# A change to a kernel

A Trainium2 kernel in raw Bass. Each change is traced through the code before it is run; then its result is given, and at the end why.

## The inputs

From the reference program:

~~~python
kernel_name = 'mk_conv_preact_d4_conv_nchw384_r4_98ae3f'
~~~

The reference program's inputs, by name, type and shape:

~~~text
x: float32 [16, 96, 16, 16]
L0_conv_row_a_logit: float32 [16]
L0_conv_row_U: float32 [16, 8]
L0_conv_row_V: float32 [16, 8]
L0_conv_row_Win: float32 [16, 96]
L0_conv_row_bin: float32 [16]
L0_conv_row_Wg: float32 [16, 96]
L0_conv_row_bg: float32 [16]
L0_conv_row_Wout: float32 [96, 16]
L0_conv_row_bout: float32 [96]
L0_conv_row_Wskip: float32 [96, 96]
L0_conv_row_bskip: float32 [96]
L0_conv_col_a_logit: float32 [16]
L0_conv_col_U: float32 [16, 8]
L0_conv_col_V: float32 [16, 8]
L0_conv_col_Win: float32 [16, 96]
L0_conv_col_bin: float32 [16]
L0_conv_col_Wg: float32 [16, 96]
L0_conv_col_bg: float32 [16]
L0_conv_col_Wout: float32 [96, 16]
L0_conv_col_bout: float32 [96]
L0_conv_col_Wskip: float32 [96, 96]
L0_conv_col_bskip: float32 [96]
L0_conv_g1_w: float32 [16, 96]
L0_conv_g1_b: float32 [16]
L0_conv_g2_w: float32 [96, 16]
L0_conv_g2_b: float32 [96]
L0_conv_norm_w: float32 [96]
L0_conv_norm_b: float32 [96]
L1_conv_conv_w: float32 [96, 192]
L1_conv_conv_b: float32 [96]
L1_conv_bn_gamma: float32 [96]
L1_conv_bn_beta: float32 [96]
L1_conv_bn_mean: float32 [96]
L1_conv_bn_var: float32 [96]
L2_conv_weight_coord: float32 [1, 4, 2]
L2_conv_radius: float32 [1, 4, 1, 1]
L2_conv_weights: float32 [1, 96, 4]
L3_conv_fft_filter: float32 [96, 8, 5]
L3_conv_w_in: float32 [96, 96]
L3_conv_w_dw: float32 [96, 1, 3, 3]
L3_conv_w_out: float32 [96, 48]
~~~

## The kernel

This version passes the check below. Parts that the changes do not touch are left out, as marked.

~~~python
import numpy as np
import concourse.bass as bass
from concourse import mybir
from contextlib import ExitStack
B, C, H, W = 16, 96, 16, 16
S, R, GR = 16, 8, 16
NP = 2
PAIRS = B // NP
PIX = H * W
N = NP * PIX
HALF = PIX // 2
LN = H * NP
K2, PAD2, NPT = 11, 5, 4
P8 = 8
NF = P8 * (P8 // 2 + 1)
HID2 = C // 2
MID = 64
CP = MID + HID2
HP = H + 2
ROWS = NP * HP - 2
WIN = 3 * P8
BIG = 1e30
GN_EPS, LN_EPS, BN_EPS = 1e-5, 1e-6, 1e-5
STEPS = PAIRS + 3
FILL = 4
SETUP_DVE_A, SETUP_DVE_STRIP, SETUP_DVE_GN1, SETUP_DVE_ALL = 3, 14, 15, 38
def active(step):
    return (step < PAIRS, 1 <= step < PAIRS + 1, 2 <= step < PAIRS + 2, 3 <= step < STEPS, 3 <= step < STEPS)
def gn_range(step):
    on = [b for b, there in enumerate(active(step)[:3]) if there]
    return (on[0], on[-1] + 1) if on else None
def weight_layout():
    cols, at = {}, 0
    for name, n in [("proj", 112), ("group", C), ("ones", C), ("g1", GR), ("nw", 1), ("nb", 1), ("g1b", 1),
                    ("bin", 1), ("bg", 1), ("alog", 1), ("vt", 32), ("ut", 32), ("id32", 32), ("g2", C), ("g2b", 1),
                    ("skr", C), ("skc", C), ("halfid", C), ("dlhs", C), ("dbias", 4),
                    ("w1", C), ("w2", C), ("cb", 1), ("gamma", 1), ("beta", 1), ("mean", 1), ("var", 1),
                    ("wc", 2 * NPT), ("rad", NPT), ("dx", W), ("bigx", W), ("dy", WIN), ("oney", WIN), ("wb", NPT * C),
                    ("win3", C), ("wout3", C), ("wdw", 9), ("filt", C), ("expand", 128), ("dft", 128), ("idft", 128),
                    ("ident", 128), ("mhalf", 16)]:
        cols[name] = (at, n)
        at += n
    return cols, at
def shape_constants():
    c = {}
    c["group"] = np.kron(np.eye(32), np.ones((3, 3))) / 6.0
    c["ones"] = np.full((C, C), 1.0 / C)
    c["halfid"] = 0.5 * np.eye(C)
    c["id32"] = np.eye(32)
    c["ident"] = np.eye(128)
    c["mhalf"] = np.full((128, 16), -0.5)
    yl, xi = np.divmod(np.arange(128), W)
    xo, q = np.arange(W), np.arange(-P8, 2 * P8)
    dx, dy = xi[:, None] - xo[None], yl[:, None] - q[None]
    c["dx"], c["dy"] = dx / PAD2, dy / PAD2
    c["bigx"] = np.where(np.abs(dx) <= PAD2, 0.0, BIG)
    c["oney"] = np.where(np.abs(dy) <= PAD2, 1.0, 1.0 - BIG)
    y, x = np.mgrid[0:P8, 0:P8]
    basis, expand = [], []
    for kx in range(P8 // 2 + 1):
        for ky in range(P8):
            own = np.zeros(NF)
            if kx in (0, P8 // 2):
                if ky > P8 // 2:
                    continue
                own[ky * 5 + kx] += 0.5
                own[(P8 - ky) % P8 * 5 + kx] += 0.5
            else:
                own[ky * 5 + kx] = 1.0
            angle = 2 * np.pi * (ky * y + kx * x) / P8
            if kx in (0, P8 // 2) and ky in (0, P8 // 2):
                basis.append(np.cos(angle) / P8)
                expand.append(own)
            else:
                basis += [np.sqrt(2) / P8 * np.cos(angle), np.sqrt(2) / P8 * np.sin(angle)]
                expand += [own, own]
    basis = np.array(basis)
    dft = np.zeros((P8, 2, P8, 2, 64))
    for b in range(2):
        dft[:, b, :, b, :] = basis.transpose(1, 2, 0)
    c["dft"] = dft.reshape(128, 128)
    c["idft"] = c["dft"].T
    c["expand"] = np.tile(np.array(expand).T, (1, 2))
    return c
def build(nc, x, wts, out):
    F32 = mybir.dt.float32
    ALU = mybir.AluOpType
    ACT = mybir.ActivationFunctionType
    AX = mybir.AxisListType
    cols, NW = weight_layout()
    ctx = ExitStack()
    with ctx:
        def sb(name, shape):
            return ctx.enter_context(nc.sbuf_tensor(name, shape, F32))
        def sem(name):
            return ctx.enter_context(nc.semaphore(name))
        wt = sb("weights", [128, NW])
        def w(name, p0=0, p1=128):
            at, n = cols[name]
            return wt[p0:p1, at:at + n]
        x0, x1, x2, x3 = (sb(f"x{i}", [C, N]) for i in range(4))
        x2_late, x_out, x0v0 = sb("x2_late", [C, N]), sb("x_out", [C, N]), sb("x0v0", [C, N])
        v_hs = sb("v_hs", [128, N])
        v0 = v_hs[0:C, :]
        v1, v2, v3 = (sb(f"v{i}", [C, N]) for i in range(1, 4))
        xs, vs = [x0, x1, x2, x3], [v0, v1, v2, v3]
        stats = sb("stats", [C, 4, NP, 6])
        halves = sb("halves", [C, 4, NP, 2])
        squares = sb("squares", [C, 4, NP, 2])
        moments = sb("moments", [C, 2, 4, NP])
        msq = sb("msq", [C, 4, NP])
        gvar = sb("gvar", [C, 4, NP])
        rstd = sb("rstd", [C, 4, NP])
        v0sq = sb("v0sq", [C, N])
        tanh_g, u_half = sb("tanh_g", [32, N]), sb("u_half", [32, N])
        mean_sq, ln_var, ln_rstd = sb("mean_sq", [GR, N]), sb("ln_var", [GR, N]), sb("ln_rstd", [GR, N])
        gu_col = sb("gu_col", [32, N])
        gu_row = sb("gu_row", [32, N])
        seq = sb("seq", [128, 2, 2, LN])
        hs = sb("hs", [128, 4 * LN])
        hs_row = sb("hs_row", [128, N])
        h_in, h1 = sb("h_in", [GR, N]), sb("h1", [GR, N])
        tanh_gate, d_half, gated = sb("tanh_gate", [C, N]), sb("d_half", [C, N]), sb("gated", [C, N])
        max_v1, max_v2, max_h, max_all = (sb(f"max{i}", [C, N]) for i in range(4))
        gelu1 = sb("gelu1", [C, N])
        bumps = sb("bumps", [128, NPT, WIN, W])
        xw = sb("xw", [128, NPT, 2, NP, C])
        y_pix = sb("y_pix", [128, 2, NP, C])
        t_pix = sb("t_pix", [128, 2 * NP, C])
        filt = sb("filt_spec", [128, C])
        spec = sb("spec", [128, 2 * NP, CP])
        tpad = sb("tpad", [CP, NP, HP, HP])
        conv = sb("conv", [CP, ROWS, W])
        gelu3, prod3 = sb("gelu3", [CP, N]), sb("prod3", [CP, N])
        gn1, hbias = sb("gn1", [C, GR]), sb("hbias", [GR, 1])
        dlhs = w("dlhs")
        dsum, dbias = sb("dsum", [C, C]), sb("dbias_half", [C, 1])
        w12, bnv, bnr, bns, bnd, bnb = sb("w12", [C, C]), *(sb(f"bn{i}", [C, 1]) for i in range(5))
        sig_a = sb("sig_a", [32, 2])
        pw_a, pw_b = sb("pw_a", [32, 15, 32]), sb("pw_b", [32, 8, 32])
        strip = sb("strip", [32, 31, S])
# ... lines 142 to 145 left out
        ayd, ay = sb("ayd", [128, NPT, WIN]), sb("ay", [128, NPT, WIN])
        axa, aya = sb("axa", [128, NPT, W]), sb("aya", [128, NPT, WIN])
        graw = sb("graw", [128, NPT, WIN, W])
        bank = [ctx.enter_context(nc.psum_tensor(f"bank{i}", [128, 512], F32)) for i in range(8)]
        p_gn = bank[0]
        p_proj, p_d = bank[1], bank[1]
        p_ssq, p_toep = bank[2], bank[2]
        p_l1, p_gate = bank[3], bank[3]
        p_conv, p_xt = bank[4], bank[4]
        p_back, p_spec = bank[5], bank[5]
        p_t, p_inv = bank[6], bank[6]
        p_out = bank[7]
        names = """weights_in x_loaded gn_stats gn_sq gn_e2 gn_group gn_moments gn_msq gn_var gn_rstd v_ready
        gn3_stats gn3_sq gn3_e2 gn3_group gn3_moments gn3_msq gn3_var gn3_rstd v3_ready
        proj_done v0sq_done ssq_done proj_read gu_done gu_row_done seq_loaded toep_done hs_read hs_loaded hs_ready
        ln_var_done ln_rstd_done h_in_done h1_done gate_done tanh_gate_done d_done d_read gated_done x0v0_done x1_done
        vert1_done vert2_done horiz_done max_done l1_done gelu1_done x2_done x2_late_done
        xt_done xw_done conv2_done y_pix_done back_done x3_done
        t_done t_pix_done spec_done spec_ready inv_done tpad_done tap_done gelu3_done prod3_done out_done x_out_done stored
        setup_pe setup_dve setup_act setup_pool lines_loaded toep_ready""".split()
        s = {n: sem(n) for n in names}
        def after(eng, name, count):
            if not isinstance(count, int) or count > 0:
                eng.wait_ge(s[name], count)
        def img(t, p0=0, p1=None):
            return t[p0:p1, :].rearrange("p (i h w) -> p i h w", i=NP, h=H)
        block = ctx.enter_context(nc.Block())
        @block.sync
        def _(sp):
            sp.dma_start(wt[:, :], wts).then_inc(s["weights_in"], 16)
            sp.dma_start(x0[:, :], x[:, 0:N]).then_inc(s["x_loaded"], 16)
            after(sp, "setup_dve", SETUP_DVE_STRIP)
# ... lines 178 to 183 left out
            def step(k, first):
# ... lines 185 to 191 left out
                if l0:
# ... lines 193 to 207 left out
                    for i in range(NP):
                        at = 2 * LN + i * 2 * W
                        sp.dma_start(back[:, i, :, :], hs[:, at:at + 2 * W]).then_inc(s["hs_loaded"], 16)
                if l3:
                    after(sp, "x_out_done", done3)
# ... lines 213 to 221 left out
        def _(pe):
            mm = nc.tensor.matmul
            pe.wait_ge(s["weights_in"], 16)
            mm(bank[0][0:32, 0:32], w("vt", 0, 16), w("ut", 0, 16), start=True, stop=True).then_inc(s["setup_pe"], 1)
            mm(bank[1][0:32, 0:32], w("ut", 0, 16), w("vt", 0, 16), start=True, stop=True).then_inc(s["setup_pe"], 1)
            for r, k in enumerate((1, 2, 4, 8)):
                n = min(k, 15 - k)
                after(pe, "setup_dve", SETUP_DVE_A + 2 * r)
                mm(bank[0][0:32, 0:n * 32], pw_b[:, k - 1, :], pw_a[:, 0:n, :], start=True, stop=True
                   ).then_inc(s["setup_pe"], 1)
                if k < 8:
                    mm(bank[1][0:32, 0:k * 32], pw_a[:, k - 1, :], pw_b[:, 0:k, :], start=True, stop=True
                       ).then_inc(s["setup_pe"], 1)
            after(pe, "setup_dve", SETUP_DVE_GN1)
            mm(bank[2][0:C, 0:GR], w("ones", 0, C), gn1[:, :], start=True, stop=True).then_inc(s["setup_pe"], 1)
            mm(bank[3][0:GR, 0:1], w("g1", 0, C), w("nb", 0, C), start=True, stop=True).then_inc(s["setup_pe"], 1)
            mm(bank[4][:, 0:C], w("expand", 0, NF), w("filt", 0, NF), start=True, stop=True).then_inc(s["setup_pe"], 1)
            after(pe, "setup_dve", SETUP_DVE_ALL)
            after(pe, "setup_pool", 3)
            def step(k, first):
                l0, l1, l2a, l2b, l3 = active(first)
                gn = gn_range(first)
                if l2b:
# ... lines 245 to 259 left out
                if l2b:
                    after(pe, "spec_ready", k - 3)
                    after(pe, "y_pix_done", k - 2)
                    for i in range(NP):
                        for co in range(2):
                            at = i * PIX + co * HALF
                            last = nc.tensor.transpose(p_back[0:C, at:at + HALF], y_pix[:, co, i, :], w("ident"))
                    last.then_inc(s["back_done"], 1)
                if l3:
                    after(pe, "gn_moments", k + 1 if gn else PAIRS + 2)
                    after(pe, "gn3_e2", k - 2)
                    gn_product(3, 4, "gn3_group")
                if l0:
                    j = k
                    after(pe, "v_ready", k + 1)
                    after(pe, "d_read", j)
                    mm(p_proj[0:112, :], w("proj", 0, C), v0, start=True, stop=True).then_inc(s["proj_done"], 1)
                    after(pe, "v0sq_done", j + 1)
                    after(pe, "hs_read", j)
                    mm(p_ssq[0:GR, :], w("ones", 0, C)[:, 0:GR], v0sq[:, :], start=True, stop=True
                       ).then_inc(s["ssq_done"], 1)
                if l2a:
                    after(pe, "v_ready", k + 1)
                    if l2b:
                        after(pe, "y_pix_done", k - 2)
                    for ci in range(2):
                        for i in range(NP):
                            at = i * PIX + ci * HALF
                            o = (ci * NP + i) * C
                            last = nc.tensor.transpose(p_xt[:, o:o + C], v2[:, at:at + HALF], w("ident", 0, C)[:, 0:C])
                    last.then_inc(s["xt_done"], 1)
                if l3:
# ... lines 292 to 298 left out
                if l1:
                    j = k - 1
                    after(pe, "v_ready", k + 1)
                    after(pe, "tanh_gate_done", j + 1)
                    mm(p_l1[0:C, :], w12[:, :], v1[:, :], start=True, stop=False)
                    after(pe, "max_done", j + 1)
                    mm(p_l1[0:C, :], w("w2", 0, C), max_all[:, :], start=False, stop=True).then_inc(s["l1_done"], 1)
                if l0:
                    j = k
                    if first == 0:
                        pe.wait_ge(s["toep_ready"], 1)
                    after(pe, "seq_loaded", 32 * (j + 1))
                    after(pe, "ln_var_done", j + 1)
                    for m in range(2):
                        for mo in range(2):
                            for ci in range(2):
                                lhs = toep[:, m, ci, mo * 128:(mo + 1) * 128]
                                if m == 0:
                                    dst = p_toep[:, mo * LN:(mo + 1) * LN]
                                else:
                                    dst = p_toep[:, 2 * LN:4 * LN].rearrange("p (i a w) -> p a i w", i=NP, a=2)[:, mo]
                                last = mm(dst, lhs, seq[:, m, ci, :], start=ci == 0, stop=ci == 1)
                    last.then_inc(s["toep_done"], 1)
                if l3:
                    j = k - 3
                    after(pe, "t_pix_done", j + 1)
                    after(pe, "x3_done", j + 1)
                    mm(p_spec[:, 0:2 * NP * C], w("dft"), t_pix[:, :, :].rearrange("p a b -> p (a b)"),
                       start=True, stop=True).then_inc(s["spec_done"], 1)
                    after(pe, "spec_ready", j + 1)
                    for c in range(2 * NP):
                        last = mm(p_inv[0:CP, c * HALF:(c + 1) * HALF], spec[:, c, :], w("idft"), start=True, stop=True)
                    last.then_inc(s["inv_done"], 1)
                if l0:
                    j = k
                    after(pe, "h1_done", j + 1)
                    if l1:
                        after(pe, "gelu1_done", k)
                    mm(p_gate[0:C, :], w("g2", 0, GR), h1[:, :], start=True, stop=True).then_inc(s["gate_done"], 1)
                    after(pe, "hs_ready", j + 1)
                    after(pe, "hs_loaded", 48 * (j + 1))
                    after(pe, "proj_read", j + 1)
                    after(pe, "h_in_done", j + 1)
                    mm(p_d[0:C, :], dlhs, v_hs[:, :], start=True, stop=True).then_inc(s["d_done"], 1)
                if l3:
                    j = k - 3
                    after(pe, "prod3_done", j + 1)
                    after(pe, "x_out_done", j)
                    mm(p_out[0:C, :], w("wout3", MID, CP), prod3[MID:CP, :], start=True, stop=True
                       ).then_inc(s["out_done"], 1)
            def gn_product(a, b, event):
                n = (b - a) * NP * 2
                mm(p_gn[0:C, 0:n], w("group", 0, C),
                   stats[:, a:b, :, :].rearrange("p a i (f t) -> p (a i f) t", f=2)[:, :, 1], start=True, stop=True)
                mm(p_gn[0:C, n:2 * n], w("group", 0, C), halves[:, a:b, :, :].rearrange("p a i f -> p (a i f)"),
                   start=True, stop=True).then_inc(s[event], 1)
            for k in range(FILL):
                step(k, k)
# ... lines 357 to 361 left out
        def _(act):
            f = nc.scalar.activation
            act.wait_ge(s["weights_in"], 16)
            f(sig_a[:, 0:1], w("alog", 0, 32), ACT.Tanh, scale=0.5).then_inc(s["setup_act"], 1)
            after(act, "setup_dve", SETUP_DVE_ALL)
            after(act, "setup_pool", 3)
            def step(k, first):
                l0, l1, l2a, l2b, l3 = active(first)
                if l2b:
                    after(act, "conv2_done", k - 2)
                    f(y_pix[:, :, :, :].rearrange("p a b c -> p (a b c)"), p_conv[:, 0:2 * NP * C], ACT.Copy
                      ).then_inc(s["y_pix_done"], 1)
                if l0:
                    j = k
                    after(act, "v_ready", k + 1)
                    after(act, "ssq_done", j)
                    f(v0sq[:, :], v0, ACT.Square).then_inc(s["v0sq_done"], 1)
                    after(act, "proj_done", j + 1)
                    after(act, "gu_done", j)
                    after(act, "ln_var_done", j)
                    hiw = "p (h i w) -> p i h w"
                    f(tanh_g[:, :].rearrange(hiw, i=NP, w=W), img(p_proj, 32, 64), ACT.Tanh, bias=w("bg", 0, 32),
                      scale=0.5)
                    f(u_half[:, :].rearrange(hiw, i=NP, w=W), img(p_proj, 0, 32), ACT.Identity, bias=w("bin", 0, 32))
                    f(mean_sq[:, :], p_proj[96:112, :], ACT.Square).then_inc(s["proj_read"], 1)
                if l3:
                    j = k - 3
                    after(act, "t_done", j + 1)
                    f(t_pix[:, :, :].rearrange("p a b -> p (a b)"), p_t[:, 0:2 * NP * C], ACT.Copy
                      ).then_inc(s["t_pix_done"], 1)
                if l0:
                    j = k
                    after(act, "gu_done", j + 1)
                    after(act, "seq_loaded", 32 * j)
                    f(gu_row[0:S, :].rearrange("p (w i h) -> p i h w", i=NP, h=H),
                      gu_col[0:S, :].rearrange("p (h i w) -> p i h w", i=NP, w=W), ACT.Copy
                      ).then_inc(s["gu_row_done"], 1)
                if l2a:
                    if l2b:
                        after(act, "x3_done", k - 2)
                    after(act, "x2_done", k - 1)
                    f(x2_late[:, :], x2[:, :], ACT.Copy).then_inc(s["x2_late_done"], 1)
                if l1:
                    j = k - 1
                    after(act, "l1_done", j + 1)
                    after(act, "x2_done", j)
                    f(gelu1[:, :], p_l1[0:C, :], ACT.Gelu, bias=bnb[:, :], scale=bns[:, :]).then_inc(s["gelu1_done"], 1)
                if l0:
                    j = k
                    after(act, "toep_done", j + 1)
                    after(act, "hs_loaded", 48 * j)
                    f(hs[:, :], p_toep[:, 0:4 * LN], ACT.Copy
                      ).then_inc(s["hs_read"], 1)
                    after(act, "h_in_done", j + 1)
                    f(h1[:, :], h_in[:, :], ACT.Gelu, bias=hbias[:, :]).then_inc(s["h1_done"], 1)
                if l3:
                    j = k - 3
                    after(act, "inv_done", j + 1)
                    after(act, "tap_done", 9 * j)
                    f(tpad[:, :, 1:1 + H, 1:1 + W], img(p_inv, 0, CP), ACT.Copy).then_inc(s["tpad_done"], 1)
                if l0:
                    j = k
                    after(act, "hs_loaded", 48 * (j + 1))
                    after(act, "d_done", j)
                    f(v_hs[C:C + S, :].rearrange("p (i h w) -> p i h w", i=NP, h=H),
                      hs_row[C:C + S, :].rearrange("p (w i h) -> p i h w", i=NP, h=H), ACT.Copy
                      ).then_inc(s["hs_ready"], 1)
                    after(act, "gate_done", j + 1)
                    after(act, "gated_done", j)
                    f(tanh_gate[:, :], p_gate[0:C, :], ACT.Tanh, bias=w("g2b", 0, C), scale=0.5
                      ).then_inc(s["tanh_gate_done"], 1)
                    after(act, "d_done", j + 1)
                    f(d_half[:, :], p_d[0:C, :], ACT.Identity, bias=dbias[:, :]).then_inc(s["d_read"], 1)
                if l3:
                    j = k - 3
# ... lines 437 to 450 left out
        def _(pool):
            tt = nc.gpsimd.tensor_tensor
            nc.gpsimd.memset(tpad[:, :, :, :], 0.0)
            nc.gpsimd.memset(spec[:, :, HID2:MID], 0.0).then_inc(s["setup_pool"], 1)
            pool.wait_ge(s["weights_in"], 16)
            nc.gpsimd.tensor_scalar(bnv[:, :], w("var", 0, C), BN_EPS, None, ALU.add).then_inc(s["setup_pool"], 1)
            pool.wait_ge(s["setup_pool"], 2)
            tt(bnr[:, :], bnv[:, :], w("mhalf", 0, C)[:, 0:1], ALU.pow).then_inc(s["setup_pool"], 1)
            pool.wait_ge(s["lines_loaded"], 64)
            for m in range(2):
                for half in range(2):
# ... lines 462 to 464 left out
            def step(k, first):
# ... lines 466 to 474 left out
                if l3:
                    after(pool, "gn3_var", k - 2)
                    after(pool, "v3_ready", k - 3)
                    tt(rstd[:, 3, :], gvar[:, 3, :], w("mhalf", 0, C)[:, 0:NP], ALU.pow).then_inc(s["gn3_rstd"], 1)
                if l0:
                    j = k
                    after(pool, "v_ready", k + 1)
                    after(pool, "x1_done", j)
                    tt(x0v0[:, :], x0[:, :], v0, ALU.add).then_inc(s["x0v0_done"], 1)
                if l0:
                    j = k
                    after(pool, "ln_var_done", j + 1)
                    after(pool, "h_in_done", j)
                    tt(ln_rstd[:, :], ln_var[:, :], w("mhalf", 0, GR)[:, 0:1].broadcast_to([GR, N]), ALU.pow
                       ).then_inc(s["ln_rstd_done"], 1)
                if l1:
                    j = k - 1
                    after(pool, "gelu1_done", j + 1)
                    after(pool, "x1_done", j + 1)
                    if l2a:
                        after(pool, "v_ready", k + 1)
                        after(pool, "x2_late_done", k - 1)
                    tt(x2[:, :], x1[:, :], gelu1[:, :], ALU.add).then_inc(s["x2_done"], 1)
                if l0:
                    j = k
                    after(pool, "gated_done", j + 1)
                    after(pool, "x0v0_done", j + 1)
                    if l1:
                        after(pool, "v_ready", k + 1)
                        after(pool, "x2_done", k)
                    tt(x1[:, :], x0v0[:, :], gated[:, :], ALU.add).then_inc(s["x1_done"], 1)
            for k in range(FILL):
                step(k, k)
# ... lines 508 to 512 left out
        def _(dve):
# ... lines 514 to 516 left out
            def link(ins):
                count[0] += 1
                ins.then_inc(s["setup_dve"], 1)
                dve.wait_ge(s["setup_dve"], count[0])
            dve.wait_ge(s["weights_in"], 16)
            dve.wait_ge(s["setup_act"], 1)
            link(ts(sig_a[:, 1:2], sig_a[:, 0:1], 0.5, 0.5, ALU.mult, ALU.add))
            dve.wait_ge(s["setup_pe"], 2)
            link(stt(pw_a[:, 0, :], w("id32", 0, 32), sig_a[:, 1:2], bank[0][0:32, 0:32], ALU.mult, ALU.add))
            link(stt(pw_b[:, 0, :], w("id32", 0, 32), sig_a[:, 1:2], bank[1][0:32, 0:32], ALU.mult, ALU.add))
            assert count[0] == SETUP_DVE_A
            got = 2
            for k in (1, 2, 4, 8):
                n = min(k, 15 - k)
                got += 2 if k < 8 else 1
                dve.wait_ge(s["setup_pe"], got)
                link(copy(pw_a[:, k:k + n, :].rearrange("p a b -> p (a b)"), bank[0][0:32, 0:n * 32]))
                if k < 8:
                    n = min(k, 8 - k)
                    link(copy(pw_b[:, k:k + n, :].rearrange("p a b -> p (a b)"), bank[1][0:32, 0:n * 32]))
            link(tt(strip[:, 16:31, :], pw_a[:, :, 0:S], pw_a[:, :, S:2 * S], ALU.add))
            link(tt(strip[:, 14::-1, :], pw_a[:, :, 0:S], pw_a[:, :, S:2 * S], ALU.add))
            link(tt(strip[:, 15, :], w("id32", 0, 32)[:, 0:S], w("id32", 0, 32)[:, S:2 * S], ALU.add))
            link(ts(strip[:, 15, :], strip[:, 15, :], 2.0, None, ALU.mult))
            assert count[0] == SETUP_DVE_STRIP, count[0]
            link(ts(gn1[:, :], w("g1", 0, C), w("nw", 0, C), None, ALU.mult))
            assert count[0] == SETUP_DVE_GN1, count[0]
            at = cols["proj"][0]
            link(ts(wt[0:C, at:at + 32], wt[0:C, at:at + 32], 0.5, None, ALU.mult))
            dve.wait_ge(s["setup_pe"], got + 1)
            link(tt(wt[0:C, at + 64:at + 80], gn1[:, :], bank[2][0:C, 0:GR], ALU.subtract))
            dve.wait_ge(s["setup_pe"], got + 2)
            link(tt(hbias[:, :], w("g1b", 0, GR), bank[3][0:GR, 0:1], ALU.add))
            dve.wait_ge(s["setup_pe"], got + 3)
            link(copy(filt[:, :], bank[4][:, 0:C]))
            link(ts(w("bin", 0, 32), w("bin", 0, 32), 0.5, None, ALU.mult))
            link(ts(w("bg", 0, 32), w("bg", 0, 32), 0.5, None, ALU.mult))
            link(ts(w("g2b", 0, C), w("g2b", 0, C), 0.5, None, ALU.mult))
            link(tt(dsum[:, :], w("skr", 0, C), w("skc", 0, C), ALU.add))
            link(stt(dlhs[0:C, :], dsum[:, :], 0.25, w("halfid", 0, C), ALU.mult, ALU.subtract))
            link(ts(dlhs[C:128, :], dlhs[C:128, :], 0.125, None, ALU.mult))
            link(nc.vector.tensor_reduce(dbias[:, :], w("dbias", 0, C), AX.X, ALU.add))
            link(ts(dbias[:, :], dbias[:, :], 0.25, None, ALU.mult))
            link(tt(w12[:, :], w("w1", 0, C), w("w2", 0, C), ALU.subtract))
            dve.wait_ge(s["setup_pool"], 3)
            link(tt(bns[:, :], bnr[:, :], w("gamma", 0, C), ALU.mult))
# ... lines 563 to 585 left out
            def statistics(a, b, ready, events, n):
# ... lines 587 to 596 left out
                stt(halves[:, a:b, :, :].rearrange(q), t[:, :, 2], 2.0 / PIX, squares[:, a:b, :, :].rearrange(q),
                    ALU.mult, ALU.add).then_inc(s[events[2]], 1)
            def group_variance(a, b, events, n):
                m = (b - a) * NP
                dve.wait_ge(s[events[0]], n)
                nc.vector.tensor_reduce(moments[:, :, a:b, :], p_gn[0:C, 0:4 * m].rearrange(
                    "p (q a i f) -> p q a i f", q=2, a=b - a, i=NP), AX.X, ALU.add).then_inc(s[events[1]], 1)
                dve.wait_ge(s[events[1]], n)
                tt(msq[:, a:b, :], moments[:, 0, a:b, :], moments[:, 0, a:b, :], ALU.mult).then_inc(s[events[2]], 1)
                dve.wait_ge(s[events[2]], n)
                q = "p a i -> p (a i)"
                stt(gvar[:, a:b, :].rearrange(q), moments[:, 1, a:b, :].rearrange(q), GN_EPS,
                    msq[:, a:b, :].rearrange(q), ALU.add, ALU.subtract).then_inc(s[events[3]], 1)
            def normalise(st):
                for i in range(NP):
                    at = slice(i * PIX, (i + 1) * PIX)
                    last = ts(vs[st][:, at], xs[st][:, at], moments[:, 0, st, i:i + 1], rstd[:, st, i:i + 1],
                              ALU.subtract, ALU.mult)
                return last
            def step(k, first):
                l0, l1, l2a, l2b, l3 = active(first)
                gn = gn_range(first)
                if gn:
                    def ready(st):
                        if st == 0:
                            dve.wait_ge(s["x_loaded"], 16 * (k + 1))
                        elif st == 1:
                            dve.wait_ge(s["x1_done"], k)
                        else:
                            dve.wait_ge(s["x2_done"], k - 1)
                    statistics(*gn, ready, ("gn_stats", "gn_sq", "gn_e2"), k + 1)
                if l2b:
# ... lines 629 to 631 left out
                    after(dve, "x_out_done", j)
                    tt(x3[:, :], x2_late[:, :], p_back[0:C, :], ALU.add).then_inc(s["x3_done"], 1)
                    statistics(3, 4, lambda st: dve.wait_ge(s["x3_done"], j + 1),
                               ("gn3_stats", "gn3_sq", "gn3_e2"), j + 1)
# ... lines 636 to 658 left out
                if l0:
# ... lines 660 to 662 left out
                    after(dve, "seq_loaded", 32 * j)
                    stt(gu_col[:, :], tanh_g[:, :], 1.0, u_half[:, :], ALU.add, ALU.mult).then_inc(s["gu_done"], 1)
                if l1:
                    j = k - 1
# ... lines 667 to 678 left out
                if l2a:
# ... lines 680 to 682 left out
                    for n in range(NPT):
                        last = tt(xw[:, n, :, :, :].rearrange("p a b c -> p (a b) c"),
                                  p_xt[:, 0:2 * NP * C].rearrange("p (a c) -> p a c", c=C),
                                  w("wb")[:, n * C:(n + 1) * C].unsqueeze(1).broadcast_to([128, 2 * NP, C]), ALU.mult)
                    last.then_inc(s["xw_done"], 1)
                if l0:
                    j = k
                    after(dve, "ssq_done", j + 1)
                    after(dve, "ln_rstd_done", j)
                    stt(ln_var[:, :], p_ssq[0:GR, :], LN_EPS, mean_sq[:, :], ALU.add, ALU.subtract
                        ).then_inc(s["ln_var_done"], 1)
                if l1:
                    j = k - 1
                    after(dve, "vert2_done", j + 1)
                    after(dve, "horiz_done", j + 1)
                    after(dve, "l1_done", j)
                    tt(max_all[:, :], max_v2[:, :], max_h[:, :], ALU.max).then_inc(s["max_done"], 1)
                if l3:
                    j = k - 3
                    after(dve, "spec_done", j + 1)
                    after(dve, "inv_done", j)
                    halves_of = "p a (b c) -> p a b c"
                    z = bass.AP(tensor=spec[:, :, :].tensor, offset=spec[:, :, :].offset,
                                ap=[list(spec[:, :, :].ap[0]), [CP, 2 * NP], [MID, 2], [1, HID2]])
                    tt(z, p_spec[:, 0:2 * NP * C].rearrange("p (a b c) -> p a b c", b=2, c=HID2),
                       filt[:, :].rearrange("p (b c) -> p b c", b=2).unsqueeze(1).broadcast_to([128, 2 * NP, 2, HID2]),
                       ALU.mult).then_inc(s["spec_ready"], 1)
                if l0:
                    j = k
                    after(dve, "ln_rstd_done", j + 1)
                    after(dve, "h1_done", j)
                    tt(h_in[:, :], p_proj[64:80, :], ln_rstd[:, :], ALU.mult).then_inc(s["h_in_done"], 1)
                if l3:
                    j = k - 3
                    after(dve, "tpad_done", j + 1)
                    after(dve, "gelu3_done", j)
                    after(dve, "prod3_done", j)
                    rows = tpad[:, :, :, :].rearrange("p i h w -> p (i h) w")
# ... lines 721 to 729 left out
                if l0:
# ... lines 731 to 733 left out
                    after(dve, "x1_done", j)
                    stt(gated[:, :], tanh_gate[:, :], 1.0, d_half[:, :], ALU.add, ALU.mult).then_inc(s["gated_done"], 1)
                if l3:
                    j = k - 3
# ... lines 738 to 745 left out
                    after(dve, "stored", 16 * j)
                    tt(x_out[:, :], x3[:, :], p_out[0:C, :], ALU.add).then_inc(s["x_out_done"], 1)
            for k in range(FILL):
                step(k, k)
# ... lines 750 to 753 left out
def packed_weights(a):
    cols, n = weight_layout()
    wt = np.zeros((128, n), np.float32)
    def put(name, value, p0=0, c0=0):
        value = np.asarray(value)
        if value.ndim == 1:
            value = value[:, None]
        at = cols[name][0] + c0
        wt[p0:p0 + value.shape[0], at:at + value.shape[1]] = value
    for name, value in shape_constants().items():
        put(name, value)
    put("proj", np.full((C, 16), 1.0 / C), c0=96)
    for i, d in enumerate(("row", "col")):
        g = {key: a[f"L0_conv_{d}_{key}"] for key in ("a_logit", "U", "V", "Win", "bin", "Wg", "bg", "Wout", "bout",
                                                      "Wskip", "bskip")}
        put("proj", g["Win"].T, c0=i * S)
        put("proj", g["Wg"].T, c0=32 + i * S)
        put("bin", g["bin"], p0=i * S)
        put("bg", g["bg"], p0=i * S)
        put("alog", g["a_logit"], p0=i * S)
        put("vt", g["V"].T, p0=i * R, c0=i * S)
        put("ut", g["U"].T, p0=i * R, c0=i * S)
        put("skr" if i == 0 else "skc", g["Wskip"].T)
        put("dlhs", g["Wout"].T, p0=C + i * S)
        put("dbias", g["bout"], c0=2 * i)
        put("dbias", g["bskip"], c0=2 * i + 1)
    put("g1", a["L0_conv_g1_w"].T)
    put("g1b", a["L0_conv_g1_b"])
    put("nw", a["L0_conv_norm_w"])
    put("nb", a["L0_conv_norm_b"])
    put("g2", a["L0_conv_g2_w"].T)
    put("g2b", a["L0_conv_g2_b"])
    put("w1", a["L1_conv_conv_w"][:, :C].T)
    put("w2", a["L1_conv_conv_w"][:, C:].T)
    for name, key in (("cb", "conv_b"), ("gamma", "bn_gamma"), ("beta", "bn_beta"), ("mean", "bn_mean"),
                      ("var", "bn_var")):
        put(name, a["L1_conv_" + key])
    put("wc", np.broadcast_to(a["L2_conv_weight_coord"].reshape(1, 2 * NPT), (128, 2 * NPT)))
    put("rad", np.broadcast_to(a["L2_conv_radius"].reshape(1, NPT), (128, NPT)))
    put("wb", np.broadcast_to(a["L2_conv_weights"][0].T.reshape(1, NPT * C), (128, NPT * C)))
    put("filt", a["L3_conv_fft_filter"].reshape(C, NF).T)
    put("win3", a["L3_conv_w_in"].T)
# ... lines 796 to 800 left out
def kernel(**inputs):
# ... lines 802 to 809 left out
    args = [nc.dram_tensor(name, v.shape, mybir.dt.from_np(v.dtype), kind="ExternalInput").ap()
            for name, v in arrays.items()]
    out = nc.dram_tensor("out_channels", (C, B * PIX), mybir.dt.float32, kind="ExternalOutput").ap()
# ... lines 813 to 816 left out
~~~

## The check

Each version is built for the chip and then run in the instruction-level simulator with its race detector on. The run must end, and the outputs must be finite and agree with the reference within bounds. A version can fail by a data race, a semaphore race, a deadlock, NaN or inf, wrong values, a read of memory that it has not written, or a refusal by the build. The simulator fills memory that was never written with NaN and refuses most reads of bytes that still belong to an earlier tile. The race detector takes semaphore waits and drains, with what follows from them, as order. Queue order serves between TensorE's matmuls and transposes, except in the row-tile case below; on another engine it does not order a compute instruction's write after an earlier compute instruction's read, whatever the distance. It also counts as data races, when nothing orders them, two engines on one PSUM bank and 32-partition quadrant, reads included; two matmuls from different row tiles of one tiling mode into one bank and quadrant; and two Pool instructions in which different Q7 cores both read or both write the same 16 partitions, the cores being counted from each operand's start partition. A wait on an engine's compute instruction covers its earlier compute instructions. Most reads of SBUF or PSUM bytes last written under another tensor's name are refused, padding included.

## Change 1, to the kernel above

~~~diff
--- before.py
+++ after.py
@@ -31,7 +31,7 @@
     return (on[0], on[-1] + 1) if on else None
 def weight_layout():
     cols, at = {}, 0
-    for name, n in [("proj", 112), ("group", C), ("ones", C), ("g1", GR), ("nw", 1), ("nb", 1), ("g1b", 1),
+    for name, n in [("proj", 64), ("ln", GR + 1), ("group", C), ("ones", C), ("g1", GR), ("nw", 1), ("nb", 1), ("g1b", GR),
                     ("bin", 1), ("bg", 1), ("alog", 1), ("vt", 32), ("ut", 32), ("id32", 32), ("g2", C), ("g2b", 1),
                     ("skr", C), ("skc", C), ("halfid", C), ("dlhs", C), ("dbias", 4),
                     ("w1", C), ("w2", C), ("cb", 1), ("gamma", 1), ("beta", 1), ("mean", 1), ("var", 1),
@@ -113,13 +113,14 @@
         rstd = sb("rstd", [C, 4, NP])
         v0sq = sb("v0sq", [C, N])
         tanh_g, u_half = sb("tanh_g", [32, N]), sb("u_half", [32, N])
-        mean_sq, ln_var, ln_rstd = sb("mean_sq", [GR, N]), sb("ln_var", [GR, N]), sb("ln_rstd", [GR, N])
+        ln_msq, ln_var, ln_rstd = (sb(n, [128, 2 * NP]) for n in ("ln_msq", "ln_var", "ln_rstd"))
         gu_col = sb("gu_col", [32, N])
         gu_row = sb("gu_row", [32, N])
         seq = sb("seq", [128, 2, 2, LN])
         hs = sb("hs", [128, 4 * LN])
         hs_row = sb("hs_row", [128, N])
-        h_in, h1 = sb("h_in", [GR, N]), sb("h1", [GR, N])
+        h_scaled, h_in, h1_pix = (sb(n, [128, 2 * NP, GR]) for n in ("h_scaled", "h_in", "h1_pix"))
+        h1 = sb("h1", [GR, N])
         tanh_gate, d_half, gated = sb("tanh_gate", [C, N]), sb("d_half", [C, N]), sb("gated", [C, N])
         max_v1, max_v2, max_h, max_all = (sb(f"max{i}", [C, N]) for i in range(4))
         gelu1 = sb("gelu1", [C, N])
@@ -132,7 +133,7 @@
         tpad = sb("tpad", [CP, NP, HP, HP])
         conv = sb("conv", [CP, ROWS, W])
         gelu3, prod3 = sb("gelu3", [CP, N]), sb("prod3", [CP, N])
-        gn1, hbias = sb("gn1", [C, GR]), sb("hbias", [GR, 1])
+        gn1, hbias = sb("gn1", [C, GR]), sb("hbias", [128, GR])
         dlhs = w("dlhs")
         dsum, dbias = sb("dsum", [C, C]), sb("dbias_half", [C, 1])
         w12, bnv, bnr, bns, bnd, bnb = sb("w12", [C, C]), *(sb(f"bn{i}", [C, 1]) for i in range(5))
@@ -149,8 +150,9 @@
         bank = [ctx.enter_context(nc.psum_tensor(f"bank{i}", [128, 512], F32)) for i in range(8)]
         p_gn = bank[0]
         p_proj, p_d = bank[1], bank[1]
-        p_ssq, p_toep = bank[2], bank[2]
-        p_l1, p_gate = bank[3], bank[3]
+        p_ln, p_toep = bank[2], bank[2]
+        p_h, p_ssq = p_ln[:, 0:2 * NP * (GR + 1)].rearrange("p (a b) -> p a b", a=2 * NP), p_ln[:, 128:128 + 2 * NP]
+        p_l1, p_h1, p_gate = bank[3], bank[3], bank[3]
         p_conv, p_xt = bank[4], bank[4]
         p_back, p_spec = bank[5], bank[5]
         p_t, p_inv = bank[6], bank[6]
@@ -158,7 +160,7 @@
         names = """weights_in x_loaded gn_stats gn_sq gn_e2 gn_group gn_moments gn_msq gn_var gn_rstd v_ready
         gn3_stats gn3_sq gn3_e2 gn3_group gn3_moments gn3_msq gn3_var gn3_rstd v3_ready
         proj_done v0sq_done ssq_done proj_read gu_done gu_row_done seq_loaded toep_done hs_read hs_loaded hs_ready
-        ln_var_done ln_rstd_done h_in_done h1_done gate_done tanh_gate_done d_done d_read gated_done x0v0_done x1_done
+        ln_msq_done ln_var_done ln_rstd_done h_scaled_done h_in_done h1_pix_done h1_back_done h1_done gate_done tanh_gate_done d_done d_read gated_done x0v0_done x1_done
         vert1_done vert2_done horiz_done max_done l1_done gelu1_done x2_done x2_late_done
         xt_done xw_done conv2_done y_pix_done back_done x3_done
         t_done t_pix_done spec_done spec_ready inv_done tpad_done tap_done gelu3_done prod3_done out_done x_out_done stored
@@ -234,7 +236,7 @@
                        ).then_inc(s["setup_pe"], 1)
             after(pe, "setup_dve", SETUP_DVE_GN1)
             mm(bank[2][0:C, 0:GR], w("ones", 0, C), gn1[:, :], start=True, stop=True).then_inc(s["setup_pe"], 1)
-            mm(bank[3][0:GR, 0:1], w("g1", 0, C), w("nb", 0, C), start=True, stop=True).then_inc(s["setup_pe"], 1)
+            mm(bank[3][:, 0:GR], w("nb", 0, C).broadcast_to([C, 128]), w("g1", 0, C), start=True, stop=True).then_inc(s["setup_pe"], 1)
             mm(bank[4][:, 0:C], w("expand", 0, NF), w("filt", 0, NF), start=True, stop=True).then_inc(s["setup_pe"], 1)
             after(pe, "setup_dve", SETUP_DVE_ALL)
             after(pe, "setup_pool", 3)
@@ -273,11 +275,15 @@
                     j = k
                     after(pe, "v_ready", k + 1)
                     after(pe, "d_read", j)
-                    mm(p_proj[0:112, :], w("proj", 0, C), v0, start=True, stop=True).then_inc(s["proj_done"], 1)
+                    mm(p_proj[0:64, :], w("proj", 0, C), v0, start=True, stop=True).then_inc(s["proj_done"], 1)
+                    after(pe, "hs_read", j)
+                    for c in range(2 * NP):
+                        mm(p_h[:, c, :], v0[:, c * HALF:(c + 1) * HALF], w("ln", 0, C), start=True, stop=True)
                     after(pe, "v0sq_done", j + 1)
-                    after(pe, "hs_read", j)
-                    mm(p_ssq[0:GR, :], w("ones", 0, C)[:, 0:GR], v0sq[:, :], start=True, stop=True
-                       ).then_inc(s["ssq_done"], 1)
+                    for c in range(2 * NP):
+                        last = mm(p_ssq[:, c:c + 1], v0sq[:, c * HALF:(c + 1) * HALF], w("ones", 0, C)[:, 0:1],
+                                  start=True, stop=True)
+                    last.then_inc(s["ssq_done"], 1)
                 if l2a:
                     after(pe, "v_ready", k + 1)
                     if l2b:
@@ -308,7 +314,7 @@
                     if first == 0:
                         pe.wait_ge(s["toep_ready"], 1)
                     after(pe, "seq_loaded", 32 * (j + 1))
-                    after(pe, "ln_var_done", j + 1)
+                    after(pe, "h_scaled_done", j + 1)
                     for m in range(2):
                         for mo in range(2):
                             for ci in range(2):
@@ -331,14 +337,17 @@
                     last.then_inc(s["inv_done"], 1)
                 if l0:
                     j = k
-                    after(pe, "h1_done", j + 1)
+                    after(pe, "h1_pix_done", j + 1)
                     if l1:
                         after(pe, "gelu1_done", k)
+                    for c in range(2 * NP):
+                        last = nc.tensor.transpose(p_h1[0:GR, c * HALF:(c + 1) * HALF], h1_pix[:, c, :], w("ident"))
+                    last.then_inc(s["h1_back_done"], 1)
+                    after(pe, "h1_done", j + 1)
                     mm(p_gate[0:C, :], w("g2", 0, GR), h1[:, :], start=True, stop=True).then_inc(s["gate_done"], 1)
                     after(pe, "hs_ready", j + 1)
                     after(pe, "hs_loaded", 48 * (j + 1))
                     after(pe, "proj_read", j + 1)
-                    after(pe, "h_in_done", j + 1)
                     mm(p_d[0:C, :], dlhs, v_hs[:, :], start=True, stop=True).then_inc(s["d_done"], 1)
                 if l3:
                     j = k - 3
@@ -378,12 +387,14 @@
                     f(v0sq[:, :], v0, ACT.Square).then_inc(s["v0sq_done"], 1)
                     after(act, "proj_done", j + 1)
                     after(act, "gu_done", j)
-                    after(act, "ln_var_done", j)
                     hiw = "p (h i w) -> p i h w"
                     f(tanh_g[:, :].rearrange(hiw, i=NP, w=W), img(p_proj, 32, 64), ACT.Tanh, bias=w("bg", 0, 32),
                       scale=0.5)
-                    f(u_half[:, :].rearrange(hiw, i=NP, w=W), img(p_proj, 0, 32), ACT.Identity, bias=w("bin", 0, 32))
-                    f(mean_sq[:, :], p_proj[96:112, :], ACT.Square).then_inc(s["proj_read"], 1)
+                    f(u_half[:, :].rearrange(hiw, i=NP, w=W), img(p_proj, 0, 32), ACT.Identity, bias=w("bin", 0, 32)
+                      ).then_inc(s["proj_read"], 1)
+                    after(act, "ssq_done", j + 1)
+                    after(act, "ln_var_done", j)
+                    f(ln_msq[:, :], p_h[:, :, GR], ACT.Square).then_inc(s["ln_msq_done"], 1)
                 if l3:
                     j = k - 3
                     after(act, "t_done", j + 1)
@@ -413,7 +424,11 @@
                     f(hs[:, :], p_toep[:, 0:4 * LN], ACT.Copy
                       ).then_inc(s["hs_read"], 1)
                     after(act, "h_in_done", j + 1)
-                    f(h1[:, :], h_in[:, :], ACT.Gelu, bias=hbias[:, :]).then_inc(s["h1_done"], 1)
+                    after(act, "h1_back_done", j)
+                    f(h1_pix[:, :, :], h_in[:, :, :], ACT.Gelu).then_inc(s["h1_pix_done"], 1)
+                    after(act, "h1_back_done", j + 1)
+                    after(act, "gate_done", j)
+                    f(h1[:, :], p_h1[0:GR, :], ACT.Copy).then_inc(s["h1_done"], 1)
                 if l3:
                     j = k - 3
                     after(act, "inv_done", j + 1)
@@ -484,8 +499,8 @@
                 if l0:
                     j = k
                     after(pool, "ln_var_done", j + 1)
-                    after(pool, "h_in_done", j)
-                    tt(ln_rstd[:, :], ln_var[:, :], w("mhalf", 0, GR)[:, 0:1].broadcast_to([GR, N]), ALU.pow
+                    after(pool, "h_scaled_done", j)
+                    tt(ln_rstd[:, :], ln_var[:, :], w("mhalf")[:, 0:2 * NP], ALU.pow
                        ).then_inc(s["ln_rstd_done"], 1)
                 if l1:
                     j = k - 1
@@ -544,9 +559,9 @@
             at = cols["proj"][0]
             link(ts(wt[0:C, at:at + 32], wt[0:C, at:at + 32], 0.5, None, ALU.mult))
             dve.wait_ge(s["setup_pe"], got + 1)
-            link(tt(wt[0:C, at + 64:at + 80], gn1[:, :], bank[2][0:C, 0:GR], ALU.subtract))
+            link(tt(w("ln", 0, C)[:, 0:GR], gn1[:, :], bank[2][0:C, 0:GR], ALU.subtract))
             dve.wait_ge(s["setup_pe"], got + 2)
-            link(tt(hbias[:, :], w("g1b", 0, GR), bank[3][0:GR, 0:1], ALU.add))
+            link(tt(hbias[:, :], w("g1b"), bank[3][:, 0:GR], ALU.add))
             dve.wait_ge(s["setup_pe"], got + 3)
             link(copy(filt[:, :], bank[4][:, 0:C]))
             link(ts(w("bin", 0, 32), w("bin", 0, 32), 0.5, None, ALU.mult))
@@ -688,8 +703,9 @@
                 if l0:
                     j = k
                     after(dve, "ssq_done", j + 1)
+                    after(dve, "ln_msq_done", j + 1)
                     after(dve, "ln_rstd_done", j)
-                    stt(ln_var[:, :], p_ssq[0:GR, :], LN_EPS, mean_sq[:, :], ALU.add, ALU.subtract
+                    stt(ln_var[:, :], p_ssq, LN_EPS, ln_msq[:, :], ALU.add, ALU.subtract
                         ).then_inc(s["ln_var_done"], 1)
                 if l1:
                     j = k - 1
@@ -697,6 +713,15 @@
                     after(dve, "horiz_done", j + 1)
                     after(dve, "l1_done", j)
                     tt(max_all[:, :], max_v2[:, :], max_h[:, :], ALU.max).then_inc(s["max_done"], 1)
+                if l0:
+                    j = k
+                    after(dve, "ln_rstd_done", j + 1)
+                    after(dve, "h1_pix_done", j)
+                    tt(h_scaled[:, :, :], p_h[:, :, 0:GR], ln_rstd[:, :].unsqueeze(2).broadcast_to([128, 2 * NP, GR]),
+                       ALU.mult).then_inc(s["h_scaled_done"], 1)
+                    after(dve, "h_scaled_done", j + 1)
+                    tt(h_in[:, :, :], h_scaled[:, :, :], hbias[:, :].unsqueeze(1).broadcast_to([128, 2 * NP, GR]),
+                       ALU.add).then_inc(s["h_in_done"], 1)
                 if l3:
                     j = k - 3
                     after(dve, "spec_done", j + 1)
@@ -707,11 +732,6 @@
                     tt(z, p_spec[:, 0:2 * NP * C].rearrange("p (a b c) -> p a b c", b=2, c=HID2),
                        filt[:, :].rearrange("p (b c) -> p b c", b=2).unsqueeze(1).broadcast_to([128, 2 * NP, 2, HID2]),
                        ALU.mult).then_inc(s["spec_ready"], 1)
-                if l0:
-                    j = k
-                    after(dve, "ln_rstd_done", j + 1)
-                    after(dve, "h1_done", j)
-                    tt(h_in[:, :], p_proj[64:80, :], ln_rstd[:, :], ALU.mult).then_inc(s["h_in_done"], 1)
                 if l3:
                     j = k - 3
                     after(dve, "tpad_done", j + 1)
@@ -762,7 +782,7 @@
         wt[p0:p0 + value.shape[0], at:at + value.shape[1]] = value
     for name, value in shape_constants().items():
         put(name, value)
-    put("proj", np.full((C, 16), 1.0 / C), c0=96)
+    put("ln", np.full((C, 1), 1.0 / C), c0=GR)
     for i, d in enumerate(("row", "col")):
         g = {key: a[f"L0_conv_{d}_{key}"] for key in ("a_logit", "U", "V", "Win", "bin", "Wg", "bg", "Wout", "bout",
                                                       "Wskip", "bskip")}
@@ -778,7 +798,7 @@
         put("dbias", g["bout"], c0=2 * i)
         put("dbias", g["bskip"], c0=2 * i + 1)
     put("g1", a["L0_conv_g1_w"].T)
-    put("g1b", a["L0_conv_g1_b"])
+    put("g1b", np.broadcast_to(a["L0_conv_g1_b"].reshape(1, GR), (128, GR)))
     put("nw", a["L0_conv_norm_w"])
     put("nb", a["L0_conv_norm_b"])
     put("g2", a["L0_conv_g2_w"].T)
~~~

### Trace

1. Hunks in order.
- `weight_layout`: `proj` 112→64, new `ln` of 17 columns, `g1b` 1→16.
- SBUF: `mean_sq` gives way to `ln_msq`; it, `ln_var` and `ln_rstd` become [128,4]. `h_scaled`, `h_in` and `h1_pix` are [128,4,16], and `h1` stays [16,512].
- `hbias` becomes [128,16].
- PSUM: in bank 2 `p_h` takes columns 0:68 and `p_ssq` columns 128:132; `p_h1` is in bank 3.
- New semaphores: `ln_msq_done`, `h_scaled_done`, `h1_pix_done`, `h1_back_done`.
- PE setup: the bank 3 product has a broadcast stationary operand.
- PE step: `proj` writes 64 rows; four `p_h` and four `p_ssq` matmuls; toep waits on `h_scaled_done`; four transposes come before gate; the `h_in_done` wait before `p_d` is dropped.
- ACT: `proj_read` moves to `u_half`; `ln_msq`, `h1_pix` and an `h1` copy are new.
- Pool: `ln_rstd` is small. DVE: setup targets `ln` and `hbias`, `ln_var` is changed, `h_scaled` and `h_in` are added and the old `h_in` removed. Packing: `ln` column 16 and `g1b`.

2. Are the shapes and the algebra right? The layout shrinks by 48-17-15 = 16 columns, and three 2 KiB buffers become 16 bytes per partition, so space falls. For c=0, `mm(p_h[:, c, :], v0[:, 0:128], w("ln", 0, C))` has K=96 and gives 128 pixels by 17. Columns 0:16 of `ln` are `gn1` minus its channel mean, since the `ones` product gives that mean; column 16 is 1/C, so it yields the pixel mean. `p_ssq` uses `w("ones")[:, 0:1]`, also 1/C, giving the mean square. `ln_var` = (ssq + eps) - mean². Then h = (sum of v0·ln)·rstd + hbias, the old value. The last c=3 uses pixels 384:512 and columns 51:68 of the bank, so all outputs stay inside it.

3. Setup. `w("nb", 0, C).broadcast_to([C, 128])` as stationary and `w("g1", 0, C)` as moving give each of 128 rows sum_c nb[c]·g1[c,g]. The stationary operand has a free step of 0. SBUF operands are a start address plus step/count pairs, and the Trainium skill names a step range only for fast weight load, which fp32 does not use; a zero step lies in that range anyway. `link(tt(hbias, w("g1b"), bank[3][:, 0:GR]))` waits on `setup_pe` got+2, the same ordinal as before. `g1b` is packed over 128 rows. The number of `link` calls is unchanged, so 38 holds. Column 16 of `ln` comes from the host by `put("ln", ..., c0=GR)`, and DVE overwrites only 0:16 before `SETUP_DVE_ALL`, which PE awaits.

4. Bank 2 over trips. Step 0: PE writes `p_h`, waits `v0sq_done` 1, writes `p_ssq`, and the last increments `ssq_done` to 1. ACT waits 1, reads `p_h[:, :, GR]` and sets `ln_msq_done` 1. DVE waits for both before reading `p_ssq`, so ACT and DVE do not meet in the bank. Pool makes `ln_rstd` from SBUF. DVE reads `p_h[:, :, 0:GR]` and sets `h_scaled_done` 1; toep then overwrites the bank. ACT reads it under `toep_done` and sets `hs_read` 1. Step 1: PE waits `hs_read` 1 ahead of the first `p_h`. Trip 5 has the same chain with `hs_read` 5, and trip 7 with 7. Could `start=True` of one slice damage another? Per the Trainium skill's PSUM page it clears bits, not data, and none of these slices accumulates later; the toep pairs over `ci` are issued back to back, so that closes too.

5. Buffer reuse for the small tensors. `ln_msq` is rewritten after `ln_var_done` j, its reader. `ln_var` is rewritten after `ln_rstd_done` j. `ln_rstd` is rewritten after `h_scaled_done` j. `h_scaled` is rewritten after `h1_pix_done` j: ACT reached that only after `h_in_done` j, and `h_in` is the reader of `h_scaled`, so the write after read on DVE is ordered through ACT. The same wait protects `h_in`. Within a step `after(dve, "h_scaled_done", j + 1)` orders the read after write on DVE. `v0sq` is rewritten after `ssq_done` j, and that increment is on the last of four matmuls.

6. Bank 1. Is dropping `h_in_done` before `p_d` safe? No DVE instruction printed reads `p_proj` now. ACT reads rows 32:64 and then 0:32; `proj_read` sits on the second and covers the first. `proj` writes 0:64 and both reads stay within it. The removed `mean_sq` took its `ln_var_done` wait with it, and that wait reappears before `ln_msq`. The next `proj` waits `d_read` j.

7. Bank 3 and the transposes. Step 1: the l1 matmuls wait `tanh_gate_done` 1 and write; ACT reads for `gelu1_done` 1. PE waits `h1_pix_done` 2 and `gelu1_done` 1, then transposes [128,16] into [16,128] four times, covering all 512 columns. ACT waits `h1_back_done` 2 and `gate_done` 1, copies `h1`, and sets `h1_done` 2. Gate waits 2 and writes rows 0:96; ACT reads it for `tanh_gate_done` 2. Each handover carries a semaphore, so the K=16 gate against the K=128 transposes does not overlap either. `h1_pix` is rewritten after `h1_back_done` j. The last l0 step (k=7) repeats the chain with 8. Identity `w("ident")` is 128×128 and matches the 128-row input, as fp32 in and out. Chunk c is image c//2 and half c%2, the flat order of v0, so gate sees the old pixel order.

8. Can the new waits form a cycle? ACT now stops for `ssq_done` j+1; PE needs `v0sq_done`, issued earlier on ACT, and `hs_read` j from the previous step. toep waits `h_scaled_done`, whose DVE predecessors include `xw`, `ln_var` and `max_all`. `xw` needs `xt_done`, issued before toep on PE; `max_all` needs `l1_done` j, the previous step. Pool reaches `ln_rstd` after `x0v0` and before `x2`, so it does not wait for `gelu1`.

9. The longest new loop is ACT stopping at `h1_back_done` j+1 in an l3 step. PE must first do spec and inv: spec needs `t_pix_done`, already issued by ACT, and `x3_done`, early on DVE; inv needs `spec_ready` from DVE, now after `h_in`. That DVE block waits only `spec_done` and `inv_done` j. The tpad copy on ACT follows, and DVE waits for `tpad_done` only after `spec_ready`. PE then transposes, since `gelu1` stands before `hs` on ACT. No edge returns to the stopped ACT instruction.

10. Is the new PE read of v0 protected from the next normalise? The waits of `step` between statistics and normalise are left out. The later `p_d` matmul on PE reads all of `v_hs`, including v0, and any order after it also covers the earlier `p_h` matmuls, a PE completion wait covering earlier instructions.

11. Operand legality. `h_scaled` has one PSUM input and one broadcast SBUF input; `h_in` has two SBUF inputs, both starting at partition 0. Pool touches SBUF only, with `w("mhalf")[:, 0:4]` filled on 128 rows. The ACT read with step 17 is aligned to 4 bytes. `h1_pix` is fully written before the transposes, `p_h1` fully before the copy.

12. Weighing: no fault was found. The riskiest new access is the DVE read of `p_h` in bank 2 against toep, closed by `after(pe, "h_scaled_done", j + 1)`; the residual doubts are the zero-step stationary operand and the unseen lines. The forecast is a pass.

Verdict before the run: it passes the check (chance of passing: 87 in 100).

### Result

The version passed the check.

## Why change 1 passed

A near version failed with a data race:

~~~text
PsumBankConflict: PSUM bank conflict (core 0): Activation READ(bank2) and the earlier PE WRITE(bank2) both use PSUM bank 2, partitions 0-31, and nothing orders them: the earlier instruction is PE instruction #23 and engine Activation is only synchronized with PE instructions through #19.
Prior Instruction I-196 :  PE Matmult out=[dt.float32@bank2_set+131:[[512, 128], [1, 1]]] in=[dt.float32@weights_set+177:[[2389, 96], [1, 1]], dt.float32@v0sq_set+384:[[512, 96], [1, 128]]] start_tensor_calc=True stop_tensor_calc=True tile_size=(128, 128) tile_position=(0, 0)  update:S[ssq_done]++1
[cut]
~~~

From that version to this one (the hunks that bear on the fault; one other is left out):

~~~diff
--- before.py
+++ after.py
@@ -279,6 +279,5 @@
                     after(pe, "hs_read", j)
                     for c in range(2 * NP):
-                        last = mm(p_h[:, c, :], v0[:, c * HALF:(c + 1) * HALF], w("ln", 0, C), start=True, stop=True)
-                    last.then_inc(s["h_done"], 1)
+                        mm(p_h[:, c, :], v0[:, c * HALF:(c + 1) * HALF], w("ln", 0, C), start=True, stop=True)
                     after(pe, "v0sq_done", j + 1)
                     for c in range(2 * NP):
@@ -394,5 +393,5 @@
                     f(u_half[:, :].rearrange(hiw, i=NP, w=W), img(p_proj, 0, 32), ACT.Identity, bias=w("bin", 0, 32)
                       ).then_inc(s["proj_read"], 1)
-                    after(act, "h_done", j + 1)
+                    after(act, "ssq_done", j + 1)
                     after(act, "ln_var_done", j)
                     f(ln_msq[:, :], p_h[:, :, GR], ACT.Square).then_inc(s["ln_msq_done"], 1)
@@ -715,4 +714,13 @@
                     after(dve, "l1_done", j)
                     tt(max_all[:, :], max_v2[:, :], max_h[:, :], ALU.max).then_inc(s["max_done"], 1)
+                if l0:
+                    j = k
+                    after(dve, "ln_rstd_done", j + 1)
+                    after(dve, "h1_pix_done", j)
+                    tt(h_scaled[:, :, :], p_h[:, :, 0:GR], ln_rstd[:, :].unsqueeze(2).broadcast_to([128, 2 * NP, GR]),
+                       ALU.mult).then_inc(s["h_scaled_done"], 1)
+                    after(dve, "h_scaled_done", j + 1)
+                    tt(h_in[:, :, :], h_scaled[:, :, :], hbias[:, :].unsqueeze(1).broadcast_to([128, 2 * NP, GR]),
+                       ALU.add).then_inc(s["h_in_done"], 1)
                 if l3:
                     j = k - 3
@@ -725,13 +733,4 @@
                        filt[:, :].rearrange("p (b c) -> p b c", b=2).unsqueeze(1).broadcast_to([128, 2 * NP, 2, HID2]),
                        ALU.mult).then_inc(s["spec_ready"], 1)
-                if l0:
-                    j = k
-                    after(dve, "ln_rstd_done", j + 1)
-                    after(dve, "h1_pix_done", j)
-                    tt(h_scaled[:, :, :], p_h[:, :, 0:GR], ln_rstd[:, :].unsqueeze(2).broadcast_to([128, 2 * NP, GR]),
-                       ALU.mult).then_inc(s["h_scaled_done"], 1)
-                    after(dve, "h_scaled_done", j + 1)
-                    tt(h_in[:, :, :], h_scaled[:, :, :], hbias[:, :].unsqueeze(1).broadcast_to([128, 2 * NP, GR]),
-                       ALU.add).then_inc(s["h_in_done"], 1)
                 if l3:
                     j = k - 3
~~~

The rule comes from the check and the message, and the PSUM skill page agrees: two engines may not use one bank and 32-partition quadrant unordered, even at different columns. In bank 2 the ACT read of `p_h[:, :, GR]` could most easily meet the four `p_ssq` matmuls that PE issues after `p_h`. `after(act, "ssq_done", j + 1)` stands before that read, and the increment sits on the last of the four.

The near version waited `h_done`, incremented on the last `p_h` matmul. Its message shows exactly this: PE synchronized "through #19", conflicting write #23, four matmuls later. That write goes to column 131 and reads `v0sq` from 384, so it is `p_ssq` with c=3. After the read, `ln_msq_done` holds back the DVE read of `p_ssq`, and `h_scaled_done` holds back toep.

The other moved block matters too. In the near version `h_scaled` followed the DVE wait on `spec_done`. In step 3 PE issues toep before the spec product, and toep waits `h_scaled_done` 4. PE and DVE would then wait on each other (from the code; not run, since the race was reported first). Here `h_scaled` precedes that wait.

The trace in hindsight. The forecast was right. Step 4 decided it: ACT waits `ssq_done` 1 before reading `p_h`, the line the near version lacks. One remark in step 3 is too narrow: the Trainium skill does not limit steps only for fast weight load, since its SBUF page also holds every `step_elem` to a 16-bit field; a step of 0 fits there too, so the conclusion stands. Step 12 ranks the DVE read against toep as riskiest, while the neighbouring fault lay in the ACT read against `p_ssq`. Step 8 lists DVE predecessors of `h_scaled_done` without noting that the `spec_done` wait must stay behind it; step 9 shows that order only from the other side. Step 10 rests on left-out lines for the waits before normalise, and step 8 leaves the lines behind `vert2_done` and `horiz_done` unexamined. The pass settles for the simulator the zero-step stationary operand of step 3 and the v0 reuse of step 10; neither is settled for the chip.

To carry over. When a second group of matmuls is put into a PSUM bank that another engine reads, and PE does not wait for that read before it issues the group, check that the reader waits for the last matmul of the group in that bank and quadrant, not for the one that made its data. When a PE wait gains a new producer on DVE, check that no DVE wait ahead of that producer needs a later PE instruction.
